# Attention phase: output projection cut into thirds and spread over more heads, with the residual load, bias add, weight prefetch and stack load rescheduled around it

A Trainium2 kernel in raw Bass, reviewed for correctness before it was run.

## The reference

~~~python
import numpy as np
import jax
import jax.numpy as jnp
def _softmax(x, axis=-1):
    return jax.nn.softmax(x, axis=axis)
def _gelu(x):
    return jax.nn.gelu(x, approximate=True)
def _silu(x):
    return jax.nn.silu(x)
def _sigmoid(x):
    return jax.nn.sigmoid(x)
def _layernorm(x, axis=-1, eps=1e-05):
    m = jnp.mean(x, axis=axis, keepdims=True)
    v = jnp.var(x, axis=axis, keepdims=True)
    return (x - m) / jnp.sqrt(v + eps)
def _scatter_add(tgt, idx, src, axis=0):
    return tgt.at[idx].add(src)
def _segment_sum(src, seg, n):
    return jax.ops.segment_sum(src, seg, n)
kernel_name = 'mk_prb_d1_jaxref_r4_77c99b'
def setup_inputs(seed: int=0):
    np.random.seed(seed)
    _w = jnp.asarray
    def _L0_attn_setup():
        import jax, jax.numpy as jnp
        import numpy as np
        B, N, D = (2, 512, 256)
        H, WS = (16, 128)
        DH = D // H
        HALF = WS // 2
        key = jax.random.key(seed)
        ks = jax.random.split(key, 5)
        return {'x': jax.random.normal(ks[0], (B, N, D), dtype=jnp.float32), 'Wqkv': jax.random.normal(ks[1], (D, 3 * D), dtype=jnp.float32) * 0.02, 'bqkv': jax.random.normal(ks[2], (3 * D,), dtype=jnp.float32) * 0.02, 'Wout': jax.random.normal(ks[3], (D, D), dtype=jnp.float32) * 0.02, 'bout': jax.random.normal(ks[4], (D,), dtype=jnp.float32) * 0.02}
    _L0_attn_in = _L0_attn_setup()
    def _L0_ffn_setup():
        import jax, jax.numpy as jnp
        import numpy as np
        NEG_INF = -1e+30
        def _moe_forward(x, router_w, router_b, w1, b1, w2, b2, top_k=2):
            B, S, D = x.shape
            E = router_w.shape[1]
            logits = jnp.einsum('bsd,de->bse', x, router_w) + router_b
            top_vals, top_idx = jax.lax.top_k(logits, top_k)
            keep = jax.nn.one_hot(top_idx, E, dtype=logits.dtype).sum(-2) > 0
            sparse_logits = jnp.where(keep, logits, NEG_INF)
            gating = jax.nn.softmax(sparse_logits, axis=-1)
            xf = x.reshape(-1, D)
            gf = gating.reshape(-1, E)
            h = jax.nn.relu(jnp.einsum('td,edh->eth', xf, w1) + b1[:, None, :])
            y = jnp.einsum('eth,ehd->etd', h, w2) + b2[:, None, :]
            out = jnp.einsum('etd,te->td', y, gf)
            return out.reshape(B, S, D)
        key = jax.random.key(seed)
        ks = jax.random.split(key, 5)
        B, S, D, E, H = (2, 512, 256, 8, 1024)
        scale = 0.02
        return {'x': jax.random.normal(ks[0], (B, S, D), dtype=jnp.float32), 'router_w': jax.random.normal(ks[1], (D, E), dtype=jnp.float32) * scale, 'router_b': jnp.zeros((E,), dtype=jnp.float32), 'w1': jax.random.normal(ks[2], (E, D, H), dtype=jnp.float32) * scale, 'b1': jnp.zeros((E, H), dtype=jnp.float32), 'w2': jax.random.normal(ks[3], (E, H, D), dtype=jnp.float32) * scale, 'b2': jnp.zeros((E, D), dtype=jnp.float32)}
    _L0_ffn_in = _L0_ffn_setup()
    _d = {'L0_attn_x': _L0_attn_in['x'], 'L0_attn_Wqkv': _L0_attn_in['Wqkv'], 'L0_attn_bqkv': _L0_attn_in['bqkv'], 'L0_attn_Wout': _L0_attn_in['Wout'], 'L0_attn_bout': _L0_attn_in['bout'], 'L0_ffn_router_w': _L0_ffn_in['router_w'], 'L0_ffn_router_b': _L0_ffn_in['router_b'], 'L0_ffn_w1': _L0_ffn_in['w1'], 'L0_ffn_b1': _L0_ffn_in['b1'], 'L0_ffn_w2': _L0_ffn_in['w2'], 'L0_ffn_b2': _L0_ffn_in['b2']}
    _x0 = _d['L0_attn_x']
    _d['L0_attn_x'] = jax.random.normal(jax.random.fold_in(jax.random.key(seed), 1), (8, 512, 256), dtype=_x0.dtype)
    del _x0
    return _d
def reference(L0_attn_x, L0_attn_Wqkv, L0_attn_bqkv, L0_attn_Wout, L0_attn_bout, L0_ffn_router_w, L0_ffn_router_b, L0_ffn_w1, L0_ffn_b1, L0_ffn_w2, L0_ffn_b2):
    def _L0_attn_ref(x, Wqkv, bqkv, Wout, bout):
        import jax, jax.numpy as jnp
        import numpy as np
        B, N, D = (2, 512, 256)
        H, WS = (16, 128)
        DH = D // H
        HALF = WS // 2
        b, n, d = x.shape
        scale = DH ** (-0.5)
        qkv = x @ Wqkv + bqkv
        q, k, v = jnp.split(qkv, 3, axis=-1)
        def heads(t):
            return t.reshape(b, n, H, DH).transpose(0, 2, 1, 3)
        q, k, v = (heads(q), heads(k), heads(v))
        scores = jnp.einsum('bhid,bhjd->bhij', q, k) * scale
        idx = jnp.arange(n)
        band = jnp.abs(idx[:, None] - idx[None, :]) <= HALF
        neg = jnp.asarray(jnp.finfo(scores.dtype).min, scores.dtype)
        scores = jnp.where(band[None, None], scores, neg)
        attn = jax.nn.softmax(scores, axis=-1)
        out = jnp.einsum('bhij,bhjd->bhid', attn, v)
        out = out.transpose(0, 2, 1, 3).reshape(b, n, d)
        return out @ Wout + bout
    def _L0_ffn_ref(x, router_w, router_b, w1, b1, w2, b2):
        import jax, jax.numpy as jnp
        import numpy as np
        NEG_INF = -1e+30
        def _moe_forward(x, router_w, router_b, w1, b1, w2, b2, top_k=2):
            B, S, D = x.shape
            E = router_w.shape[1]
            logits = jnp.einsum('bsd,de->bse', x, router_w) + router_b
            top_vals, top_idx = jax.lax.top_k(logits, top_k)
            keep = jax.nn.one_hot(top_idx, E, dtype=logits.dtype).sum(-2) > 0
            sparse_logits = jnp.where(keep, logits, NEG_INF)
            gating = jax.nn.softmax(sparse_logits, axis=-1)
            xf = x.reshape(-1, D)
            gf = gating.reshape(-1, E)
            h = jax.nn.relu(jnp.einsum('td,edh->eth', xf, w1) + b1[:, None, :])
            y = jnp.einsum('eth,ehd->etd', h, w2) + b2[:, None, :]
            out = jnp.einsum('etd,te->td', y, gf)
            return out.reshape(B, S, D)
        return _moe_forward(x, router_w, router_b, w1, b1, w2, b2, top_k=2)
    x = L0_attn_x
    xn = _layernorm(x, axis=-1)
    x = x + _L0_attn_ref(xn, L0_attn_Wqkv, L0_attn_bqkv, L0_attn_Wout, L0_attn_bout) + _L0_ffn_ref(xn, L0_ffn_router_w, L0_ffn_router_b, L0_ffn_w1, L0_ffn_b1, L0_ffn_w2, L0_ffn_b2)
    return x
_drawn_inputs = setup_inputs
def setup_inputs(seed=0):
    import zlib
    import numpy as np
    out = dict(_drawn_inputs(seed))
    spreads = {'L0_ffn_router_b': (0.0, 0.303), 'L0_ffn_b1': (0.0, 0.537), 'L0_ffn_b2': (0.0, 0.1)}
    factors = {'L0_attn_Wqkv': 6.085, 'L0_attn_bqkv': 7.665, 'L0_attn_Wout': 5.009, 'L0_attn_bout': 2.933}
    for name, (base, spread) in spreads.items():
        noise = np.random.default_rng([zlib.crc32(name.encode()), seed]).standard_normal(out[name].shape)
        drawn = base * np.exp(spread * noise) if base else spread * noise
        out[name] = jnp.asarray(drawn.astype(out[name].dtype))
    for name, factor in factors.items():
        out[name] = (out[name] * factor).astype(out[name].dtype)
    return out
~~~

## The kernel before

This version passed the check below.

Parts that the change does not touch are left out, as marked.

~~~python
import math
from contextlib import ExitStack
import concourse.bass as bass
from concourse import mybir
from concourse.alu_op_type import AluOpType as ALU
F32 = mybir.dt.float32
F32R = mybir.dt.float32r
I32 = mybir.dt.int32
U32 = mybir.dt.uint32
ACT = mybir.ActivationFunctionType
AX = mybir.AxisListType.X
P = 128
B, N, D = 8, 512, 256
T = B * N
H, DH = 16, 16
HALF = 64
E, F = 8, 1024
DC = D // P
FC = F // P
TB = N // P
NT = T // P
HC = P // DH
ROWS = 2 * P
STEPS = (2 * T + E * (ROWS - 1)) // ROWS
RING = 3
assert STEPS % RING == 0
SLOTS = STEPS * ROWS
HT = SLOTS // P
EPS = 1e-5
GP = 2
GROUPS = H // (2 * GP)
STACK = 12 * 16
WIDE = 3 * D + 2 * E
QW = N + HALF
SENT = -(-2 * NT // (B - 2))
LAST_SENT = 2 * NT - SENT * (B - 3)
QK_SPLIT = 4 * 2 * DC * N
SCALE = -DH ** -0.5
FAR = 3.0e38
# ... lines 40 to 46 left out
START = 1
# ... lines 48 to 63 left out
def norm_project(nc, g):
    with ExitStack() as ctx:
        def sb(name, shape, dt=F32):
            return ctx.enter_context(nc.sbuf_tensor(name, shape, dt))
        by = {"sp": [], "pool": [], "v": [], "act": [], "pe": []}
        def sem(name, engine):
            by[engine].append(ctx.enter_context(nc.semaphore(name)))
            return by[engine][-1]
        ps = ctx.enter_context(nc.psum_tensor("ps_project", [P, 8, 512], F32))
# ... lines 73 to 136 left out
        with nc.Block() as block:
# ... lines 138 to 195 left out
            def _(pool):
# ... lines 197 to 224 left out
                pool.iota(g.token, [[P, NT]], base=0, channel_multiplier=1,
                          allow_small_or_imprecise_dtypes=True).then_inc(s_const, 1)
                pool.wait_ge(s_const, 3 + START)
                pool.affine_select(out=g.band[:], in_=g.band[:], compare_op=ALU.is_ge, fill=FAR, base=2 * HALF,
# ... lines 229 to 233 left out
            def _(v):
                start(v, by["v"])
                v.sem_inc(s_qklo, 1)
                def statistics(b, ring):
# ... lines 238 to 246 left out
                    v.wait_ge(s_stats, 2 * b + 2 + START)
                    v.tensor_scalar(var[:], mv[:, :, 1], EPS, None, ALU.add).then_inc(s_var, 1)
                def inverse_root(b, fresh=False):
                    if not fresh:
# ... lines 251 to 310 left out
            def _(act):
# ... lines 312 to 315 left out
                def hi_of_tokens(b, ring):
                    for c in range(DC):
                        act.wait_ge(s_tr, 2 * b + c + 1 + START)
                        act.activation(xt_hi[:, ring, c], ps[:, bank_t[c], :], ACT.Copy).then_inc(s_hi, 1)
                def norm(b, ring, fresh=False):
                    act.wait_ge(s_rstd, b + 1 + START)
# ... lines 322 to 405 left out
def attend(nc, g):
    with ExitStack() as ctx:
        def sb(name, shape, dt=F32):
            return ctx.enter_context(nc.sbuf_tensor(name, shape, dt))
        by = {"sp": [], "pool": [], "v": [], "act": [], "pe": []}
        def sem(name, engine):
            by[engine].append(ctx.enter_context(nc.semaphore(name)))
            return by[engine][-1]
        W = 2 * P
        SPAN = 3 * W + P
        WT = 4
        ps = ctx.enter_context(nc.psum_tensor("ps_attend", [P, 8, 512], F32))
# ... lines 418 to 484 left out
        s_alo = sem("s_alo", "pool")
        s_proj = sem("s_proj", "pe")
        s_done = sem("s_done", "v")
        s_biased = sem("s_biased", "pool")
        s_entry = sem("s_entry", "pool")
        s_rows = sem("s_rows", "sp")
        s_sent = ctx.enter_context(nc.semaphore("s_sent"))
        bank_s, bank_t, bank_o, bank_m = ((0, 1), (2, 3)), (4, 5), 6, 7
        heads = DC * HC
        x_rows = g.x.rearrange("b (t p) d -> b p t d", p=P)
        out_rows = g.out.rearrange("b (t p) d -> b p t d", p=P)
        def at_tile(i):
            return slice(W * i, W * i + (P if i == TB - 1 else W))
        def each_batch(eng, batch):
            batch(0, True, False)
            with eng.Fori(1, B - 1) as b:
                batch(b, False, False)
            batch(B - 1, False, True)
        with nc.Block() as block:
            @block.sync
            def _(sp):
                start(sp, by["sp"])
                sp.dma_start(wo_raw, g.Wout.rearrange("(c p) n -> p c n", p=P)).then_inc(s_in, 16)
                sp.dma_start(b_o[:], g.bout.partition_broadcast(P)).then_inc(s_in, 16)
                sp.dma_start(b_v[:], g.bqkv[2 * D:3 * D].rearrange("(c p) -> p c", p=P),
                             allow_slow_non_contiguous=True).then_inc(s_in, 16)
                def next_stack(b, n):
                    sp.wait_ge(s_s, heads * b + 2 * GP * (n - 1) + START)
                    sp.sem_inc(g.tick, 1)
                    load_stack(sp, g, b, n)
                def batch(b, first, last=False):
                    next_stack(b, 2)
                    next_stack(b, 3)
                    if not first:
                        sp.wait_ge(s_done, 2 * b + START)
                        sp.sem_inc(g.tick, 1)
                        sp.dma_start(out_rows[ds(b - 1, 1)].rearrange("b p t d -> (b p) t d"), xb[:]
                                     ).then_inc(s_out, 16)
                        sp.wait_ge(s_wload, 32 * b - 32 + START)
                        sp.sem_inc(g.tick, 1)
                        sp.dma_start(g.w1_of(b - 1), g.w1[ds(b - 1, 1)].rearrange("e (c p) f -> (e p) c f", p=P)
                                     ).then_inc(s_wload, 16)
                        sp.wait_ge(s_out, 16 * b + START)
                        sp.sem_inc(g.tick, 1)
                    sp.dma_start(xb[:], x_rows[ds(b, 1)].rearrange("b p t d -> (b p) t d")).then_inc(s_xb, 16)
                    if last:
                        sp.wait_ge(s_sent, 16 * 2 * NT)
                        sp.dma_start(g.rows[:], g.table_dram.rearrange("(p h) w -> p h w", p=P)
                                     ).then_inc(s_rows, 16)
                        for half in range(2):
                            m = slice(half * FC // 2, (half + 1) * FC // 2)
                            sp.wait_ge(s_vm, heads * b + HC * (half + 1) + START)
                            sp.dma_start(g.w2_of(b - 1)[:, m],
                                         g.w2[ds(b - 1, 1)].rearrange("e (m p) d -> (e p) m d", p=P)[:, m]
                                         ).then_inc(s_wload, 16)
                        sp.wait_ge(s_done, 2 * b + 2 + START)
                        sp.dma_start(out_rows[ds(b, 1)].rearrange("b p t d -> (b p) t d"), xb[:]).then_inc(s_out, 16)
                    else:
                        next_stack(b, 4)
                        if not first:
                            sp.dma_start(g.w2_of(b - 1), g.w2[ds(b - 1, 1)].rearrange("e (m p) d -> (e p) m d", p=P)
                                         ).then_inc(s_wload, 16)
                        next_stack(b, 5)
                batch(0, True)
                with sp.Fori(1, B - 1) as b:
                    batch(b, False)
                batch(B - 1, False, True)
                sp.wait_ge(s_rows, 16 + START)
                sp.wait_ge(s_out, 16 * B + START)
                sp.wait_ge(s_wload, 32 * (E - 1) + 16 + START)
            @block.gpsimd
            def _(pool):
                start(pool, by["pool"])
                def copy_entries(b, sent):
                    tiles = ds((b - 2) * SENT, sent)
                    pool.tensor_copy(entry[:, 0:sent], g.entry[:].rearrange("p t k w -> p (t k) w")[:, tiles, :]
                                     ).then_inc(s_entry, 1)
                    pool.tensor_copy(entry_at[:, 0:sent], g.entry_at[:].rearrange("p t k -> p (t k)")[:, tiles]
                                     ).then_inc(s_entry, 1)
                    pool.wait_ge(s_entry, 2 * b - 2 + START)
                    pool.sem_inc(g.tick, 1)
                def send(at):
                    pool.indirect_dma_start(
                        g.table_dram, bass.IndirectOffsetOnAxis(ap=entry_at[:, at:at + 1], axis=0),
                        entry[:, at, :], None, bounds_check=SLOTS - 1, oob_is_err=False).then_inc(s_sent, 16)
                def repeat_inverse(u):
                    pool.wait_ge(s_rec, u + 1 + START)
                    pool.sem_inc(g.tick, 1)
                    pool.tensor_copy(inv[:], inv_s[:].unsqueeze(3).to_broadcast([P, TB, HC, DH])).then_inc(s_inv, 1)
                def split_output(u, c, fresh):
                    pool.wait_ge(s_a, u + 1 + START)
                    pool.sem_inc(g.tick, 1)
                    if not fresh:
                        pool.wait_ge(s_proj, u - c + START)
                        pool.sem_inc(g.tick, 1)
                    pool.tensor_copy(a_hi[:, c], inv_t[:]).then_inc(s_ahi, 1)
                    pool.wait_ge(s_ahi, u + 1 + START)
                    pool.sem_inc(g.tick, 1)
                    pool.tensor_tensor(a_lo[:, c], inv_t[:], a_hi[:, c].bitcast(F32), ALU.subtract).then_inc(s_alo, 1)
                def batch(b, first, last):
                    second = isinstance(b, int) and b == 1
                    for n in range(heads):
                        m, j, ring = heads * b + n, n % HC, n % 2
                        if not (first and n < 2):
                            pool.wait_ge(s_pv, m - 1 + START)
                            pool.sem_inc(g.tick, 1)
                        old = DH * ((j - 2) % HC)
                        pool.memset(v_m[:, ring, :, :, old:old + DH].rearrange("p h t d -> p (h t) d").bitcast(F32), 0.0)
                        pool.tensor_copy(v_m[:, ring, :, :, DH * j:DH * (j + 1)].rearrange("p h t d -> p (h t) d"),
                                         g.v_chunk(b, n // HC)[:, :, DH * j:DH * (j + 1)]
                                         ).then_inc(s_vm, 1)
                        if j == HC - 1:
                            repeat_inverse(2 * b + n // HC)
                        if j == 1 and not (first and n == 1):
                            split_output(2 * b + n // HC - 1, (n // HC - 1) % DC, first)
                        if second and n == heads - 1:
                            pool.wait_ge(s_placed, 1 + START)
                        if not first and not second:
                            sent = LAST_SENT if last else SENT
                            if n == 2:
                                copy_entries(b, sent)
                            if 2 <= n <= sent // 2 + 1:
                                send(2 * n - 4)
                                send(2 * n - 3)
                            if n == sent // 2 + 2 and sent % 2:
                                send(sent - 1)
                            if n == heads - 2 and not last:
                                pool.wait_ge(s_sent, 16 * SENT * (b - 1))
                                pool.sem_inc(g.tick, 1)
                        if n == heads - TB:
                            if first:
                                pool.wait_ge(s_bo, 1 + START)
                            pool.wait_ge(s_xb, 16 * b + 16 + START)
                            pool.sem_inc(g.tick, 1)
                        if n >= heads - TB:
                            t = n - heads + TB
                            ins = pool.tensor_tensor(xb[:, t], xb[:, t], b_o[:], ALU.add)
                        if n == heads - 1:
                            ins.then_inc(s_biased, 1)
                batch(0, True, False)
                batch(1, False, False)
                with pool.Fori(2, B - 1) as b:
                    batch(b, False, False)
                batch(B - 1, False, True)
                split_output(2 * B - 1, DC - 1, False)
            @block.vector
            def _(v):
                start(v, by["v"])
                def mask(b, k, half, fresh=False):
                    m, ring = heads * b + k, k % WT
                    if half == 0:
                        v.wait_ge(s_s, m + 1 + START)
                        if not fresh:
                            v.wait_ge(s_t, 2 * (m - WT + 1) + START)
                            v.sem_inc(g.tick, 1)
                    for i in (2 * half, 2 * half + 1):
                        cols = at_tile(i)
                        bank = bank_s[k % 2][i // 2]
                        ins = v.tensor_tensor_reduce(
                            out=wt[:, ring, cols], in0=ps[:, bank, cols.start % 512:(cols.stop - 1) % 512 + 1],
                            in1=edge[:] if i == TB - 1 else band[:], scale=1.0, scalar=FAR, op0=ALU.add, op1=ALU.min,
                            accum_out=low[:, ring, i:i + 1])
                        if i % 2:
                            ins.then_inc(s_low, 1)
                def lo_of_weights(b, k, h):
                    m, (hi, lo) = heads * b + k, (pt[:, k % 2, 0], pt[:, k % 2, 1])
                    f, l = h * 512, min(SPAN, h * 512 + 512)
                    v.wait_ge(s_phi, 2 * m + h + 1 + START)
                    v.tensor_tensor(lo[:, f:l], ps[:, bank_t[h], 0:l - f], hi[:, f:l].bitcast(F32),
                                    ALU.subtract).then_inc(s_plo, 1)
                def invert(b, c, fresh):
                    u = 2 * b + c
                    v.wait_ge(s_exp, heads * b + HC * (c + 1) + START)
                    if not fresh:
                        v.wait_ge(s_inv, u + START)
                    v.reciprocal(inv_s[:], total[:, c]).then_inc(s_rec, 1)
                def normalise(u):
                    v.wait_ge(s_pv, HC * (u + 1) + START)
                    v.wait_ge(s_invs, u + 1 + START)
                    v.tensor_tensor(inv_t[:], ps[:, bank_o, :], inv_t[:], ALU.mult).then_inc(s_a, 1)
                def add_projected(b, h, bank=bank_m):
                    v.wait_ge(s_biased, b + 1 + START)
                    v.wait_ge(s_proj, 2 * b + h + 1 + START)
                    v.tensor_tensor(xb[:, 2 * h:2 * h + 2], ps[:, bank, :].rearrange("p (t d) -> p t d", d=D),
                                    xb[:, 2 * h:2 * h + 2], ALU.add).then_inc(s_done, 1)
                def per_tile(a):
                    return a.unsqueeze(2).to_broadcast([P, NT, E])
                order = g.expert_rank.unsqueeze(1).to_broadcast([P, NT, E])
                def find_top(n, part):
                    left = g.logits if n == 0 else rest
                    if part == 0:
                        v.tensor_reduce(top[:, n, :], left, AX, ALU.max).then_inc(s_top, 1)
                        v.wait_ge(s_top, 6 * n + 1 + START)
                        v.tensor_tensor(tied, left, per_tile(top[:, n, :]), ALU.is_equal).then_inc(s_top, 1)
                    elif part == 1:
                        v.wait_ge(s_top, 6 * n + 2 + START)
                        v.tensor_tensor(tied, tied, order, ALU.mult).then_inc(s_top, 1)
# ... lines 682 to 704 left out
                def place_experts():
# ... lines 706 to 708 left out
                    v.wait_ge(s_rank, 3 + START)
                    v.tensor_scalar(steps_i[:], total_i[:], ROWS.bit_length() - 1, None,
                                    ALU.arith_shift_right).then_inc(s_rank, 1)
                    v.wait_ge(s_rank, 4 + START)
# ... lines 713 to 718 left out
                    v.wait_ge(s_rank, 7 + START)
                    v.tensor_scalar(first_row[:], first_row[:], float(ROWS), None, ALU.mult)
                    v.tensor_tensor(through, through, count, ALU.subtract).then_inc(s_rank, 1)
                def place_tokens():
# ... lines 723 to 733 left out
                def write_entries():
                    v.wait_ge(s_rank, 12 + START)
                    v.tensor_copy(row_i[:], slot[:]).then_inc(s_rank, 1)
                    v.wait_ge(s_rank, 13 + START)
                    v.tensor_scalar(part_i[:, 0], row_i[:], P.bit_length() - 1, None, ALU.arith_shift_right)
                    v.tensor_scalar(part_i[:, 1], row_i[:], P - 1, None, ALU.bitwise_and).then_inc(s_rank, 1)
                    v.wait_ge(s_rank, 14 + START)
                    v.tensor_copy(part[:], part_i[:]).then_inc(s_rank, 1)
                    v.wait_ge(s_rank, 15 + START)
                    v.scalar_tensor_tensor(out=g.entry_at[:].rearrange("p t k -> p k t"), in0=part[:, 1],
                                           scalar=float(HT), in1=part[:, 0], op0=ALU.mult, op1=ALU.add)
                    v.wait_ge(s_ratio, 1 + START)
                    v.tensor_scalar(denom[:], ratio[:], 1.0, None, ALU.add).then_inc(s_rank, 1)
                    v.wait_ge(s_rank, 16 + START)
                    v.reciprocal(gate[:], denom[:]).then_inc(s_rank, 1)
                    v.wait_ge(s_rank, 17 + START)
                    v.tensor_copy(g.entry[:, :, 0, 1], gate[:])
                    v.tensor_tensor(g.entry[:, :, 1, 1], ratio[:], gate[:], ALU.mult)
                    v.tensor_copy(g.entry[:, :, :, 0].bitcast(I32), g.token.unsqueeze(2).to_broadcast([P, NT, 2])
                                  ).then_inc(s_placed, 1)
                def name_steps():
                    v.tensor_tensor(passed, g.step_iota.unsqueeze(2).to_broadcast([P, STEPS, E]),
                                    steps_end[:].unsqueeze(1).to_broadcast([P, STEPS, E]), ALU.is_ge
                                    ).then_inc(s_rank, 1)
                    v.wait_ge(s_rank, 18 + START)
                    v.tensor_reduce(expert_f[:], passed, AX, ALU.add).then_inc(s_rank, 1)
                    v.wait_ge(s_rank, 19 + START)
                    v.tensor_scalar(g.step_expert[:], expert_f[:], float(E - 1), None, ALU.min)
                for k in range(WT - 1):
                    for half in range(2):
                        mask(0, k, half, True)
                def batch(b, first, last):
                    second = isinstance(b, int) and b == 1
                    for n in range(heads):
                        if n % HC == HC - 1:
                            invert(b, n // HC, first and n == HC - 1)
                        if n % HC == 1 and not (first and n == 1):
                            normalise(2 * b + n // HC - 1)
                        if n in (4, 6) and not first:
                            add_projected(b - 1, (n - 4) // 2)
                        if first and n in (3, 4, 5, 6, 11, 12):
                            k = (3, 4, 5, 6, 11, 12).index(n)
                            find_top(k // 3, k % 3)
                        if first and n == 14:
                            count_tokens()
                        if second and n == 3:
                            place_experts()
                        if second and n == 5:
                            place_tokens()
                        if second and n == 11:
                            write_entries()
                        if second and n == 13:
                            name_steps()
                        for half in range(2):
                            lo_of_weights(b, n, half)
                            if not (last and n + 3 >= heads):
                                mask(b, n + 3, half, first and n == 0)
                        if first and n == 3:
                            v.wait_ge(s_wohi, 1 + START)
                            v.tensor_tensor(wo_lo[:], wo_raw, wo_hi[:].bitcast(F32), ALU.subtract
                                            ).then_inc(s_wolo, 1)
                            v.wait_ge(s_bias, 1 + START)
                            v.tensor_tensor(b_o[:], b_o[:], ps[:, bank_m, 0:D], ALU.add).then_inc(s_bo, 1)
                batch(0, True, False)
                batch(1, False, False)
                with v.Fori(2, B - 1) as b:
                    batch(b, False, False)
                batch(B - 1, False, True)
                normalise(2 * B - 1)
                add_projected(B - 1, 0)
                add_projected(B - 1, 1, bank_t[0])
            @block.scalar
            def _(act):
                start(act, by["act"])
                def exponentials(b, k, half):
                    m, c, j, ring = heads * b + k, k // HC % DC, k % HC, k % WT
                    if j == 0 and half == 0 and k:
                        act.wait_ge(s_rec, 2 * b + k // HC - 1 + START)
                    act.wait_ge(s_low, 2 * m + half + 1 + START)
                    for i in (2 * half, 2 * half + 1):
# ... lines 814 to 818 left out
                def hi_of_weights(b, k, fresh):
                    m = heads * b + k
                    if not fresh:
                        act.wait_ge(s_pv, m - 1 + START)
                    for h in range(2):
                        act.wait_ge(s_t, 2 * m + h + 1 + START)
                        f, l = h * 512, min(SPAN, h * 512 + 512)
                        act.activation(pt[:, k % 2, 0, f:l], ps[:, bank_t[h], 0:l - f], ACT.Copy).then_inc(s_phi, 1)
                def inverse_out(u, fresh):
                    act.wait_ge(s_invt, u + 1 + START)
                    if not fresh:
                        act.wait_ge(s_alo, u + START)
                    act.activation(inv_t[:, HALF:N], ps[:, bank_m, 0:N - HALF], ACT.Copy)
                    act.activation(inv_t[:, 0:HALF], ps[:, bank_m, N - HALF:N], ACT.Copy).then_inc(s_invs, 1)
                exponentials(0, 0, 0)
                exponentials(0, 0, 1)
                exponentials(0, 1, 0)
                def batch(b, first, last):
                    for n in range(heads):
                        hi_of_weights(b, n, first and n < 2)
# ... lines 839 to 845 left out
                        if first and n == 2:
                            act.wait_ge(s_in, 48 + START)
                            act.activation(wo_hi[:], wo_raw, ACT.Copy).then_inc(s_wohi, 1)
                        if not (last and n + 2 >= heads):
                            exponentials(b, n + 2, 0)
                each_batch(act, batch)
                inverse_out(2 * B - 1, False)
            @block.tensor
            def _(pe):
                start(pe, by["pe"])
                def scores(b, k, fresh=False):
                    m, ring = heads * b + k, k % 2
                    group, a, h = k // (2 * GP), k // 2 % GP, k % 2
                    if k % (2 * GP) == 0:
                        pe.wait_ge(g.s_stack[group % 2], STACK * (GROUPS // 2 * b + group // 2 + 1) + START)
                    if not fresh:
                        pe.wait_ge(s_low, 2 * m - 2 + START)
                    at = (2 * GP * (group % 2) + 2 * a + h) * QW
                    q = q_st[:, at:at + QW + HALF]
                    kk = k_st[:, group % 2, a]
                    for i in range(TB - 1):
                        pe.matmul(ps[:, bank_s[ring][i // 2], W * (i % 2):W * (i % 2) + W],
                                  q[:, P * (i + 1):P * (i + 2)], kk[:, P * i:P * i + W], start=True, stop=True)
                    out = ps[:, bank_s[ring][1], W:W + P]
                    pe.matmul(out, q[:, N:N + P], kk[:, N - P:N], start=True, stop=False)
                    pe.matmul(out, q[:, 0:P], kk[:, 0:P], start=False, stop=True).then_inc(s_s, 1)
                def transposes(b, k, fresh):
                    m, ring = heads * b + k, k % WT
                    pe.wait_ge(s_exp, m + 1 + START)
                    order = (2 * W + P, 3 * W, 0, P, W, W + P, 2 * W)
                    for n, f in enumerate(order):
                        if n % TB == 0 and not fresh:
                            pe.wait_ge(s_plo, 2 * m + n // TB - 1 + START)
                        ins = pe.transpose(ps[:, bank_t[n // TB], n % TB * P:(n % TB + 1) * P],
                                           wt[:, ring, f:f + P], g.ident[:])
                        if n == TB - 1 or n == len(order) - 1:
                            ins.then_inc(s_t, 1)
                def weighted_values(b, k):
                    m, j, ring = heads * b + k, k % HC, k % 2
                    pe.wait_ge(s_vm, m + 1 + START)
                    pe.wait_ge(s_plo, 2 * m + 2 + START)
                    if j == 0:
                        pe.wait_ge(s_a, 2 * b + k // HC + START)
                    hi, lo = pt[:, ring, 0], pt[:, ring, 1]
                    for t, (a, z, o) in enumerate(((3 * HALF, 3 * P, 0), (3 * P, 5 * P, HALF),
                                                   (5 * P, 7 * P, 3 * HALF), (0, 3 * HALF, 5 * HALF))):
                        for p, (vv, w) in enumerate(((0, hi), (0, lo), (1, hi))):
                            rows = P if j == 0 and p == 0 else max(80, DH * (j + 1))
                            ins = pe.matmul(ps[0:rows, bank_o, o:o + z - a], v_m[:, ring, vv, t, 0:rows], w[:, a:z],
                                            start=(j == 0 and t == 0 and p == 0),
                                            stop=(j == HC - 1 and t == TB - 1 and p == 2),
                                            skip_group_check=True)
                    ins.then_inc(s_pv, 1)
                def transpose_inverse(u):
                    pe.wait_ge(s_inv, u + 1 + START)
                    for i in range(TB):
                        ins = pe.transpose(ps[:, bank_m, i * P:(i + 1) * P],
                                           inv[:, i].rearrange("p h d -> p (h d)"), g.ident[:])
                    ins.then_inc(s_invt, 1)
                def project(b, h, bank=bank_m):
                    pe.wait_ge(s_wolo, 1 + START)
                    pe.wait_ge(s_alo, 2 * b + 2 + START)
                    if bank == bank_m:
                        pe.wait_ge(s_done, 2 * b + h + START)
                    for t in range(2):
                        k = 0
                        tok = (2 * h + t) * P
                        for c in range(DC):
                            for a, w in ((a_hi, wo_hi), (a_lo, wo_hi), (a_hi, wo_lo)):
                                ins = pe.matmul(ps[:, bank, t * D:(t + 1) * D], a[:, c, tok:tok + P],
                                                w[:, c, :], start=(k == 0), stop=(k == 5))
                                k += 1
                    ins.then_inc(s_proj, 1)
                scores(0, 0, True)
                scores(0, 1, True)
                scores(0, 2)
                pe.wait_ge(s_in, 48 + START)
                for c in range(DC):
                    ins = pe.matmul(ps[:, bank_m, 0:D], b_v[:, c:c + 1].to_broadcast([P, P]), wo_raw[:, c, :],
                                    start=(c == 0), stop=(c == DC - 1))
                ins.then_inc(s_bias, 1)
                def batch(b, first, last):
                    for n in range(heads):
                        after_first = not (first and n == 0)
                        transposes(b, n, not after_first)
                        if n % HC == 0 and after_first:
                            transpose_inverse(2 * b + n // HC - 1)
                        if not (last and n + 3 >= heads):
                            scores(b, n + 3)
                        if after_first:
                            weighted_values(b, n - 1)
                        if n in (3, 5) and not first:
                            project(b - 1, (n - 3) // 2)
                        if first and n == 13:
                            sel = both.rearrange("p t e -> p (t e)")
                            pe.wait_ge(s_pick, 1 + START)
                            pe.wait_ge(s_invs, 1 + START)
                            pe.matmul(ps[:, bank_m, 0:NT * E], g.before, sel, start=True, stop=True).then_inc(s_count, 1)
                            pe.matmul(ps[:, bank_m, NT * E:2 * NT * E], g.ones, sel, start=True, stop=True,
                                      skip_group_check=True).then_inc(s_count, 1)
                each_batch(pe, batch)
                transpose_inverse(2 * B - 1)
                weighted_values(B - 1, heads - 1)
                project(B - 1, 0)
                project(B - 1, 1, bank_t[0])
def experts(nc, g):
    with ExitStack() as ctx:
        def sb(name, shape, dt=F32):
            return ctx.enter_context(nc.sbuf_tensor(name, shape, dt))
        by = {"sp": [], "pool": [], "v": [], "act": [], "pe": []}
        def sem(name, engine):
            by[engine].append(ctx.enter_context(nc.semaphore(name)))
            return by[engine][-1]
        def dma_sem(name):
            return ctx.enter_context(nc.semaphore(name))
        ps = ctx.enter_context(nc.psum_tensor("ps_experts", [P, 8, 512], F32))
        w1_hi = sb("w1_hi", [P, DC, F], F32R)
        w1_lo = sb("w1_lo", [P, DC, F], F32R)
        w2_hi = sb("w2_hi", [P, FC, D], F32R)
        w2_lo = sb("w2_lo", [P, FC, D], F32R)
        b1 = sb("b1_s", [P, E * FC])
        b2 = sb("b2_s", [P, E, D])
        index = sb("index", [P, RING, 2], U32)
        target = sb("target", [P, 2], U32)
        xg = sb("xg", [P, RING, 2, D])
        xt_hi = sb("xgt_hi", [P, DC, ROWS], F32R)
# ... lines 972 to 1000 left out
        s_summed = sem("s_summed", "pool")
        bank_h, bank_t, bank_y = (0, 1, 2, 3), 4, (5, 6)
        FG, MG = F // 2, FC // 2
        out_tokens = g.out.rearrange("b n d -> (b n) d")
        def expert_of(eng, s):
            return eng.value_load(g.step_expert[0:1, ds(s, 1)], min_val=0, max_val=E - 1)
        with nc.Block() as block:
            @block.sync
# ... lines 1009 to 1019 left out
            def _(pool):
                start(pool, by["pool"])
                def gather(s, row_step, ring):
                    pool.tensor_copy(index[:, ring], g.rows[:, ds(2 * row_step, 2), 0].bitcast(U32)).then_inc(s_idx, 1)
                    pool.wait_ge(s_idx, s + 1 + START)
                    pool.sem_inc(g.tick, 1)
# ... lines 1026 to 1035 left out
                with pool.Fori(0, STEPS // RING) as trip:
                    for turn in range(RING):
                        s = RING * trip + turn
                        pool.tensor_copy(target[:], g.rows[:, ds(2 * s, 2), 0].bitcast(U32)).then_inc(s_target, 1)
                        pool.wait_ge(s_target, s + 1 + START)
                        pool.sem_inc(g.tick, 1)
# ... lines 1042 to 1212 left out
def build(nc, g):
    with ExitStack() as ctx:
        def sb(name, shape, dt=F32):
            return ctx.enter_context(nc.sbuf_tensor(name, shape, dt))
        g.xn_dram = nc.dram_tensor("xn_rows", (T, D), F32).ap()
        g.hi_dram = nc.dram_tensor("qk_hi", (B, 2 * DC, P, N), F32).ap()
        g.lo_dram = nc.dram_tensor("qk_lo", (B, 2 * DC, P, N), F32).ap()
        g.table_dram = nc.dram_tensor("table", (SLOTS, 2), F32).ap()
# ... lines 1221 to 1264 left out
        g.tick = ctx.enter_context(nc.semaphore("tick"))
        g.s_stack = [ctx.enter_context(nc.semaphore(f"s_stack{ring}")) for ring in range(2)]
        g.hi_rows = g.hi_dram.rearrange("b (w c) (a h r) n -> b w c h r a n", w=2, h=2, r=DH)
        g.lo_rows = g.lo_dram.rearrange("b (w c) (a h r) n -> b w c h r a n", w=2, h=2, r=DH)
        with ExitStack() as front:
            g.q_st = front.enter_context(nc.sbuf_tensor("q_st", [P, 4 * GP * QW + HALF], F32R))
            g.q_heads = g.q_st[:, HALF:HALF + 4 * GP * QW].rearrange("p (r a h n) -> p r a h n", r=2, a=GP, h=2)[:, :, :, :, 0:N]
            g.band = front.enter_context(nc.sbuf_tensor("band", [P, 2 * P], F32))
            g.edge = front.enter_context(nc.sbuf_tensor("edge", [P, P], F32))
            g.v_m = front.enter_context(nc.sbuf_tensor("v_m", [P, 2, 2, TB, P], F32R))
            g.k_st = front.enter_context(nc.sbuf_tensor("k_st", [P, 2, GP, N], F32R))
# ... lines 1276 to 1284 left out
def kernel(**inputs):
# ... lines 1286 to 1289 left out
    g = Shared({
        name: nc.dram_tensor(f"in_{name}", a.shape, mybir.dt.from_np(a.dtype), kind="ExternalInput").ap()
        for name, a in arrays.items()})
    g.out = nc.dram_tensor("out", (B, N, D), F32, kind="ExternalOutput").ap()
# ... lines 1294 to 1297 left out
~~~

## The change

The output projection of the previous batch ran as two bursts of twelve matmuls and delayed the heads around it. The change issues it in six parts of four matmuls, one per head from head 2 to head 7, and moves the vector engine's residual adds to heads 5 and 8. On the sync queue the next batch's q/k stack and the residual rows now go ahead of the expert weight prefetch. The bias add on GpSimd starts one head later, so that the residual load has time to land.

~~~diff
--- before.py
+++ after.py
@@ -519,15 +519,19 @@
                         sp.wait_ge(s_done, 2 * b + START)
                         sp.sem_inc(g.tick, 1)
                         sp.dma_start(out_rows[ds(b - 1, 1)].rearrange("b p t d -> (b p) t d"), xb[:]
                                      ).then_inc(s_out, 16)
+                    if not last:
+                        next_stack(b, 4)
+                    if not first:
+                        sp.wait_ge(s_out, 16 * b + START)
+                        sp.sem_inc(g.tick, 1)
+                    sp.dma_start(xb[:], x_rows[ds(b, 1)].rearrange("b p t d -> (b p) t d")).then_inc(s_xb, 16)
+                    if not first:
                         sp.wait_ge(s_wload, 32 * b - 32 + START)
                         sp.sem_inc(g.tick, 1)
                         sp.dma_start(g.w1_of(b - 1), g.w1[ds(b - 1, 1)].rearrange("e (c p) f -> (e p) c f", p=P)
                                      ).then_inc(s_wload, 16)
-                        sp.wait_ge(s_out, 16 * b + START)
-                        sp.sem_inc(g.tick, 1)
-                    sp.dma_start(xb[:], x_rows[ds(b, 1)].rearrange("b p t d -> (b p) t d")).then_inc(s_xb, 16)
                     if last:
                         sp.wait_ge(s_sent, 16 * 2 * NT)
                         sp.dma_start(g.rows[:], g.table_dram.rearrange("(p h) w -> p h w", p=P)
                                      ).then_inc(s_rows, 16)
@@ -539,9 +543,8 @@
                                          ).then_inc(s_wload, 16)
                         sp.wait_ge(s_done, 2 * b + 2 + START)
                         sp.dma_start(out_rows[ds(b, 1)].rearrange("b p t d -> (b p) t d"), xb[:]).then_inc(s_out, 16)
                     else:
-                        next_stack(b, 4)
                         if not first:
                             sp.dma_start(g.w2_of(b - 1), g.w2[ds(b - 1, 1)].rearrange("e (m p) d -> (e p) m d", p=P)
                                          ).then_inc(s_wload, 16)
                         next_stack(b, 5)
@@ -610,15 +613,14 @@
                                 send(sent - 1)
                             if n == heads - 2 and not last:
                                 pool.wait_ge(s_sent, 16 * SENT * (b - 1))
                                 pool.sem_inc(g.tick, 1)
-                        if n == heads - TB:
+                        if n == heads - 3:
                             if first:
                                 pool.wait_ge(s_bo, 1 + START)
                             pool.wait_ge(s_xb, 16 * b + 16 + START)
                             pool.sem_inc(g.tick, 1)
-                        if n >= heads - TB:
-                            t = n - heads + TB
+                        for t in {heads - 3: (0,), heads - 2: (1, 2), heads - 1: (3,)}.get(n, ()):
                             ins = pool.tensor_tensor(xb[:, t], xb[:, t], b_o[:], ALU.add)
                         if n == heads - 1:
                             ins.then_inc(s_biased, 1)
                 batch(0, True, False)
@@ -768,10 +770,10 @@
                         if n % HC == HC - 1:
                             invert(b, n // HC, first and n == HC - 1)
                         if n % HC == 1 and not (first and n == 1):
                             normalise(2 * b + n // HC - 1)
-                        if n in (4, 6) and not first:
-                            add_projected(b - 1, (n - 4) // 2)
+                        if n in (5, 8) and not first:
+                            add_projected(b - 1, (n - 5) // 3)
                         if first and n in (3, 4, 5, 6, 11, 12):
                             k = (3, 4, 5, 6, 11, 12).index(n)
                             find_top(k // 3, k % 3)
                         if first and n == 14:
@@ -901,22 +903,23 @@
                     for i in range(TB):
                         ins = pe.transpose(ps[:, bank_m, i * P:(i + 1) * P],
                                            inv[:, i].rearrange("p h d -> p (h d)"), g.ident[:])
                     ins.then_inc(s_invt, 1)
-                def project(b, h, bank=bank_m):
+                def project(b, h, part=None, bank=bank_m):
                     pe.wait_ge(s_wolo, 1 + START)
                     pe.wait_ge(s_alo, 2 * b + 2 + START)
                     if bank == bank_m:
                         pe.wait_ge(s_done, 2 * b + h + START)
-                    for t in range(2):
-                        k = 0
-                        tok = (2 * h + t) * P
-                        for c in range(DC):
-                            for a, w in ((a_hi, wo_hi), (a_lo, wo_hi), (a_hi, wo_lo)):
-                                ins = pe.matmul(ps[:, bank, t * D:(t + 1) * D], a[:, c, tok:tok + P],
-                                                w[:, c, :], start=(k == 0), stop=(k == 5))
-                                k += 1
-                    ins.then_inc(s_proj, 1)
+                    products = [(t, c, a, w) for t in range(2) for c in range(DC)
+                                for a, w in ((a_hi, wo_hi), (a_lo, wo_hi), (a_hi, wo_lo))]
+                    third = len(products) // 3
+                    for k, (t, c, a, w) in enumerate(products):
+                        if part is None or k // third == part:
+                            tok = (2 * h + t) * P
+                            ins = pe.matmul(ps[:, bank, t * D:(t + 1) * D], a[:, c, tok:tok + P], w[:, c, :],
+                                            start=(k % 6 == 0), stop=(k % 6 == 5), skip_group_check=True)
+                    if part in (None, 2):
+                        ins.then_inc(s_proj, 1)
                 scores(0, 0, True)
                 scores(0, 1, True)
                 scores(0, 2)
                 pe.wait_ge(s_in, 48 + START)
@@ -927,16 +930,19 @@
                 def batch(b, first, last):
                     for n in range(heads):
                         after_first = not (first and n == 0)
                         transposes(b, n, not after_first)
+                        if n == HC and not first:
+                            pe.wait_ge(s_done, 2 * b + START)
+                            pe.sem_inc(g.tick, 1)
                         if n % HC == 0 and after_first:
                             transpose_inverse(2 * b + n // HC - 1)
                         if not (last and n + 3 >= heads):
                             scores(b, n + 3)
                         if after_first:
                             weighted_values(b, n - 1)
-                        if n in (3, 5) and not first:
-                            project(b - 1, (n - 3) // 2)
+                        if 2 <= n <= 7 and not first:
+                            project(b - 1, (n - 2) // 3, (n - 2) % 3)
                         if first and n == 13:
                             sel = both.rearrange("p t e -> p (t e)")
                             pe.wait_ge(s_pick, 1 + START)
                             pe.wait_ge(s_invs, 1 + START)
@@ -946,9 +952,9 @@
                 each_batch(pe, batch)
                 transpose_inverse(2 * B - 1)
                 weighted_values(B - 1, heads - 1)
                 project(B - 1, 0)
-                project(B - 1, 1, bank_t[0])
+                project(B - 1, 1, bank=bank_t[0])
 def experts(nc, g):
     with ExitStack() as ctx:
         def sb(name, shape, dt=F32):
             return ctx.enter_context(nc.sbuf_tensor(name, shape, dt))
~~~

## The check

The check is the build for the chip, then a run in the instruction-level simulator with its race detector on. The run must end, and the outputs must be finite and agree with the reference within bounds. The ways it can end:

A. it passes
B. a data race: two accesses to the same memory (SBUF, PSUM or DRAM) that nothing orders, a PSUM bank conflict among them
C. a semaphore race: a wait that different increments can meet, or an increment or clear that is not ordered with a wait and can change what the wait sees
D. deadlock or hang: instructions wait on each other for ever, whether the build finds the cycle, the simulator stops, or the run times out
E. NaN or inf turns up in an output or on the way
F. wrong values: finite, but they differ from the reference by more than the check allows
G. a read of memory that was never written or still holds another tile's data, or an access out of bounds
H. the build refuses the kernel: no space, an operand or instruction that the hardware rules do not allow, or a check of the builder such as low-precision accumulation
I. the chip stops the program with an error

## The review, before the run

**PSUM bank 7 (`bank_m`), the highest risk.** In a batch b after the first, its users up to `transpose_inverse(2b)` are, in order, as follows.
- The tensor engine runs `transpose_inverse(2b-1)` at n=0, and the scalar engine reads it in `inverse_out`.
- `project(b-1,0)` runs at n=2,3,4, and the vector engine reads it at n=5.
- `project(b-1,1)` runs at n=5,6,7, and the vector engine reads it at n=8.
- `transpose_inverse(2b)` runs at n=8.

Each hand-over is ordered:
- Scalar read before project: `pe.wait_ge(s_alo, 2 * b + 2 + START)`, called with b-1, needs `split_output(2b-1)`. That needs `s_a`, hence `normalise`, hence `s_invs`, which the scalar engine raises after its read. Starting at n=2 instead of n=3 keeps this chain.
- First add before the second project: `pe.wait_ge(s_done, 2 * b + h + START)` with b-1 and h=1 asks for 2b-1, which is the add at n=5.
- Second add before the next inverse: this read moved from n=6 to n=8, so it needs its own guard. The new `pe.wait_ge(s_done, 2 * b + START)` at `n == HC` stands before `transpose_inverse`.

**Accumulation split over heads.** `third` is 4, so the parts hold k=0..3, 4..7 and 8..11. `start` falls on k=0 and k=6, `stop` on k=5 and k=11. The start at k=6 clears the written bits of the whole bank, as the Trainium skill's PSUM page says, but the t=0 group closed at k=5. Matmuls between parts go to banks 0–3, 4–5 and 6, never 7. The order of the sums is unchanged.

**`s_proj`.** There is one increment per complete half, at n=4 and n=7, so two per batch as before. The adds wait for 2b-1 and 2b, which matches. The two final calls use `part=None` and increment once each. `bank=bank_t[0]` is now passed by keyword, as the new parameter requires.

**`a_hi`/`a_lo` live longer, to n=7.** GpSimd overwrites chunk 0 at its n=9 behind `pool.wait_ge(s_proj, u - c + START)`, which is 2b. Both halves are then finished.

**Deadlock at n=8.** The tensor engine waits there for the vector add at vector n=8. That add needs `s_proj` from tensor n=7 and `s_biased` from batch b-1. Vector n=7 needs `scores(b,10)`, issued at tensor n=7, and scalar `hi_of_weights(b,7)`. Nothing needs tensor work behind the new wait.

**Sync queue.** It now waits for `s_done` 2b, then in `next_stack(b, 4)` for `s_s` 16b+12, which is `scores(b,11)` at tensor n=8 behind the new wait. That wait is met by vector n=8, independent of the sync queue. Stack 3, needed at n=9, was issued before. Stack 4 is needed at n=13. GpSimd asks for `s_xb` only at n=13, after its own `v_m` copy for that head. In batch 0 the load waits for `s_s` 12, which tensor n=8 supplies. No cycle.

**`xb`.** Store after `s_done` 2b, load after `s_out` 16b, bias after `s_xb` 16b+16, adds after `s_biased`. Tiles 0, then 1 and 2, then 3 cover all four, and the last instruction carries the increment.

**Weight loads.** The waits before the w1 load are a superset of the old ones, and w2 keeps the same set, so any overlay of freed memory stays protected. `s_wload` 32b-32 counts every earlier load. The end value is 6·32+48 = 240 = 32·7+16.

**Stack semaphores.** `s_stack[0]` for group 4 rises only after group 2's scores have passed their own wait, so neither can meet the other's count.

**Other.** `g.tick` gains a tensor-engine increment, but no visible line waits on it. The counts matmul in batch 0 at n=13 keeps its guards.

**Least trusted place:** the moved vector read of `bank_m` at n=8 against `transpose_inverse`, because some scalar-engine lines are not shown. Wherever `inverse_out` sits near heads 7 to 9, the vector add at n=8 needs only scalar work up to `hi_of_weights(b,7)`.

Chances: A 89%, B 4%, C 1%, D 3%, E 0.5%, F 1%, G 0.5%, H 1%, I 0%.

Forecast: A.

## The result

The version passed the check. It also gave the right result on a Trainium2 chip.

## An earlier try

An earlier version of this change failed with a data race:

~~~text
PsumBankConflict: PSUM bank conflict (core 0): PE WRITE(ps_attend) and the earlier DVE READ(ps_attend) both use PSUM bank 7, partitions 0-31, and nothing orders them: the earlier instruction is DVE instruction #511 and engine PE is only synchronized with DVE instructions through #506. Two engines may not access one 2048-byte PSUM bank within the same 32-partition quadrant at the same time, reads included and whether or not their bytes overlap (here partitions 0-127 on DVE and 0-127 on PE): the bank is one single-ported RAM per partition and the hardware does not arbitrate. On trn2 the NEFF runs to completion and NRT reports TRAINIUM_NC_ERROR_TYPE_PSUM_COLLISION (NRT_EXEC_COMPLETED_WITH_ERR, code 1004), a colliding read can return corrupted data and a colliding Activation or DVE write is mostly dropped; measured for every pairing of a PE write, an Activation read or write and a DVE read or write in one block, clean across quadrants and across banks. Order the two with a semaphore wait, or put them on different banks. (neuron-cc's scheduler fences such pairs, in a pass concourse does not run; Tile serializes the accesses to each PSUM bank.)
[cut]
~~~

From that version to this one:

~~~diff
--- before.py
+++ after.py
@@ -925,18 +925,21 @@
                 pe.wait_ge(s_in, 48 + START)
                 for c in range(DC):
                     ins = pe.matmul(ps[:, bank_m, 0:D], b_v[:, c:c + 1].to_broadcast([P, P]), wo_raw[:, c, :],
                                     start=(c == 0), stop=(c == DC - 1))
                 ins.then_inc(s_bias, 1)
                 def batch(b, first, last):
                     for n in range(heads):
                         after_first = not (first and n == 0)
                         transposes(b, n, not after_first)
+                        if n == HC and not first:
+                            pe.wait_ge(s_done, 2 * b + START)
+                            pe.sem_inc(g.tick, 1)
                         if n % HC == 0 and after_first:
                             transpose_inverse(2 * b + n // HC - 1)
                         if not (last and n + 3 >= heads):
                             scores(b, n + 3)
                         if after_first:
                             weighted_values(b, n - 1)
                         if 2 <= n <= 7 and not first:
                             project(b - 1, (n - 2) // 3, (n - 2) % 3)
                         if first and n == 13:
~~~

## Which parts matter

Each of these was run through the same check:

- the change without its part at lines 523 to 523 (from `sp.wait_ge(s_wload, 32 * b - 32 + START)`) of the kernel before: deadlocked ("DeadlockException: Deadlock detected! / simulate(): machine quiescent with 5 timeline(s) still parked — deadlock: /   core 0 I-1284: parked on SemWait { wait: SyncWait { sync_type: semaphore, id: 148, ant_name: Some("s_s"), wait_mode: sem_ge_reg, wait_value: None, wait_reg: Some("SP_tmp_1281") }, receive_overhead_ns: 0 }")
- the change without its part at lines 527 to 543 (from `sp.wait_ge(s_out, 16 * b + START)`) of the kernel before: failed with a data race ("RaceCondition: Single-core race (core 0) / WRITE(xb) without proper synchronization with prior op WRITE(xb) that updates s_xb to 17, but this WRITE only waited on s_xb >= 0. Both are SDMA packets (numbered per (queue, engine) ring, over the whole run, in the order their producers registered them): prior is packets on HWDGE queue of SP (qSPDynamicHW) engines 0,1,2,3,4,5,6,7,8,9,10,11,12,13,14,15 (#116 on engine 0); current is packets on HWDGE queue of SP (qSPDynamicHW) engines 0,1,2,3,4,5,6,7,8,9,10,11,12,13,14,15 (#117 on engine 0): same ring (engine 0),")
- the change without its part at lines 910 to 931 (from `for t in range(2):`) of the kernel before: failed with a data race ("PsumBankConflict: PSUM bank conflict (core 0): DVE READ(ps_attend) and the earlier PE WRITE(ps_attend) both use PSUM bank 7, partitions 0-31, and nothing orders them: the earlier instruction is PE instruction #1003 and engine DVE is only synchronized with PE instructions through #979. Two engines may not access one 2048-byte PSUM bank within the same 32-partition quadrant at the same time, reads included and whether or not their bytes overlap (here partitions 0-127 on PE and 0-127 on DVE): the bank is one single-ported RAM per partition and the hardware ")

## Why

**Second residual add against the next transpose, bank 7.** This place decided between the earlier try and this version. The vector engine reads `bank_m` in `add_projected(b - 1, 1)`, now at its n=8. The tensor engine overwrites the same bank in `transpose_inverse(2b)` at its own n=8.

In the kernel before, that add stood at n=6 and was ordered by side effect. On the vector engine it preceded `lo_of_weights(b, 7)`, whose `s_plo` increment `transposes(b, 8)` waits for. At n=8 the add comes after `lo_of_weights(b, 7)`. The wait on `s_inv` does not help either, because its chain starts at `invert`, at vector n=7. So every old wait of the tensor engine can be met before the add runs.

The new `pe.wait_ge(s_done, 2 * b + START)` at `n == HC` closes this. `s_done` rises twice per batch, so 2b means that both adds of batch b-1 are done. The earlier try differs from this version only in these lines, and it failed on bank 7 with a PE write after an unordered DVE read. The message gives DVE #511, synchronized through #506. Between `lo_of_weights(b, 7, 1)` and the add stand two mask reductions.

**First add against the second half.** The parts of `project(b - 1, 1)` each wait for `s_done` 2(b-1)+1 = 2b-1. That is the add at vector n=5, which itself waits for `s_biased` from batch b-1 and for `s_proj` 2b-1 from tensor n=4. A failure here was not run.

**One `s_proj` increment per half.** `if part in (None, 2):` raises the semaphore only after k=8..11. In the run with the old body, which also lacked the new wait, every one of the six calls wrote all twelve products and incremented. The call at n=2 already meets the add's wait, while the calls at n=3 and n=4 write bank 7 again. That run failed with a DVE read against an earlier PE write on bank 7. It does not isolate the new wait; the earlier try does.

**Accumulation.** `k % 6` keeps start and stop on the borders of each six-product group. The t=0 group closes at k=5, before the next start in that bank. No visible matmul between the parts writes bank 7. The passing comparison agrees.

**Sync queue.** Two runs show what follows when the moved loads are dropped or doubled.
- Without the inserted lines, both the residual load and `next_stack(b, 4)` vanish. In batch 0 the tensor engine stops at n=13 in `scores(0, 16)`, which needs that stack. GpSimd stops at its n=13 on `s_xb`. By count, the sync queue passes `next_stack(0, 5)` and parks in the first trip at `next_stack(1, 2)`, which needs scores behind the tensor engine's stop. The log shows SP parked on `s_s` with a register value.
- Without the removals, `xb` and stack 4 are loaded twice, and the log shows that the second write of `xb` has not waited for the first. Being on the same ring did not order them.

Neither run tests the new order of the loads. For that, counting shows no cycle: `next_stack(b, 4)` needs `scores(b, 11)` at tensor n=8, behind the new wait, and the add it waits for needs nothing later from the sync queue.

**Not settled.** No run alone moved the bias add, removed the `s_out` wait, or gave the new wait another value. A target of 2b+1 should hang, since that add lies in the next batch; not run.

## On a chip

The version gave the right result on a Trainium2 chip; what stays open is how firmly that one outcome shows the order of accesses. The Trainium skill's PSUM page says the hardware does not arbitrate a bank collision and that readers near the edge of an overlap can get wrong data without the error being raised. The ordering therefore rests on the code's waits and the race detector, more than on the chip's result.

## The review in hindsight

The forecast was right, and the deciding step was this: "this read moved from n=6 to n=8, so it needs its own guard. The new `pe.wait_ge(s_done, 2 * b + START)` at `n == HC` stands before `transpose_inverse`." The earlier try lacked exactly that guard and failed on that bank. The review also named this pair as the place to trust least.

One step is thin. The review says the moved read needs a guard but not what had ordered it at n=6. The `s_plo` wait in `transposes` and the place of `lo_of_weights(b, 7)` on the vector engine show that the old order was a side effect of program position, lost by the move.

The `s_proj` count, one increment per half, was also checked correctly. The run with the old body, where every call also wrote all twelve products, shows an add let through before the last writes of its bank.

## What to carry to other kernels

When a read of a shared PSUM bank moves later in one engine's stream, find which wait of the next writer covered it before, and check whether that wait's increment now comes ahead of the read. If it does and no other wait covers the read, the writer needs a new one, such as a wait on the read's own increment. When a producer is cut into parts, check that each consumer's wait can be met only after every part has finished, and recount the increments per wait; parts that are DMAs need not finish in issue order. When a DMA is moved in a queue, check that it is issued exactly once: the missing loads ended in a deadlock here, and a doubled one raced with itself on the same ring.
